# A change to a kernel

A Trainium2 kernel in raw Bass. Each change is traced through the code before it is run; then its result is given, and at the end why.

## The inputs

The reference program's inputs, by name, type and shape:

~~~text
x: float32 [8, 128, 256]
ctx_2048: float32 [8, 128, 256]
mask_BxSxS2_ff0: float32 [8, 128, 128]
mask_BxS2_bk0: bool [8, 128]
g_xattn: float32 [4]
g_ffn: float32 [4]
L0_xattn_ssm_kernel: float32 [16, 256]
L0_xattn_D: float32 [16]
L0_ffn_router_w: float32 [32, 256]
L0_ffn_e_bias: float32 [32]
L0_ffn_W_gate: float32 [32, 256, 128]
L0_ffn_W_up: float32 [32, 256, 128]
L0_ffn_W_down: float32 [32, 128, 256]
L0_ffn_shared_gate: float32 [256, 256]
L0_ffn_shared_up: float32 [256, 256]
L0_ffn_shared_down: float32 [256, 256]
L1_xattn_Wq: float32 [256, 256]
L1_xattn_bq: float32 [256]
L1_xattn_Wkv: float32 [256, 512]
L1_xattn_bkv: float32 [512]
L1_xattn_Wp: float32 [256, 256]
L1_xattn_bp: float32 [256]
L1_ffn_router_w: float32 [16, 256]
L1_ffn_router_bias: float32 [16]
L1_ffn_Wu: float32 [16, 256, 128]
L1_ffn_Wg: float32 [16, 256, 128]
L1_ffn_Wd: float32 [16, 128, 256]
L1_ffn_Su: float32 [1, 256, 256]
L1_ffn_Sg: float32 [1, 256, 256]
L1_ffn_Sd: float32 [1, 256, 256]
L2_xattn_Wq: float32 [256, 256]
L2_xattn_bq: float32 [256]
L2_xattn_Wk: float32 [256, 256]
L2_xattn_bk: float32 [256]
L2_xattn_Wv: float32 [256, 256]
L2_xattn_bv: float32 [256]
L2_ffn_gate_w: float32 [1024, 256]
L2_ffn_gate_b: float32 [1024]
L2_ffn_val_w: float32 [1024, 256]
L2_ffn_val_b: float32 [1024]
L2_ffn_out_w: float32 [256, 1024]
L2_ffn_out_b: float32 [256]
L3_ffn_Wg: float32 [256, 8]
L3_ffn_w1: float32 [8, 256, 1024]
L3_ffn_w2: float32 [8, 1024, 256]
~~~

## The kernel

This version passes the check below. Parts that the changes do not touch are left out, as marked.

~~~python
from contextlib import ExitStack
import concourse.bass as bass
from concourse import mybir
P = 128
NT = 8
T = P * NT
D = 256
DC = D // P
LN_EPS = 1e-5
MAGIC = 12582912.0
F32 = mybir.dt.float32
BF16 = mybir.dt.bfloat16
F16 = mybir.dt.float16
# ... lines 14 to 20 left out
class Chain:
    def __init__(self, eng, sem):
        self.eng, self.sem, self.n = eng, sem, 0
    def mark(self, ins):
        self.n += 1
        return ins.then_inc(self.sem, 1)
    def wait(self):
        self.eng.wait_ge(self.sem, self.n)
    def step(self, ins):
        self.mark(ins)
        self.wait()
def build(nc, A, out):
    ctx = ExitStack()
    sems = {}
    def sem(name):
        if name not in sems:
            sems[name] = ctx.enter_context(nc.semaphore(name))
        return sems[name]
    def sb(name, shape, dt=F32):
        return ctx.enter_context(nc.sbuf_tensor(name, shape, dt))
    with ctx:
        psum = ctx.enter_context(nc.psum_tensor("psum", [P, 8 * 512], F32))
        bank = [psum[:, i * 512:(i + 1) * 512] for i in range(8)]
        x = sb("x", [P, NT, D])
        xn = sb("xn", [P, NT, D])
# ... lines 46 to 49 left out
        identb = sb("identb", [P, P], BF16)
        minus_base = sb("minus_base", [P, P], F16)
        identh = sb("identh", [P, P], F16)
        onesb = sb("onesb", [P, P], BF16)
        gates = sb("gates", [P, 8])
        tg = sb("tg", [P, 8])
# ... lines 56 to 61 left out
        both = sb("both", [P, ARENA + WRING])
        arena = both[:, 0:ARENA]
        wring = both[:, ARENA:ARENA + WRING]
        class Region:
            def __init__(self, buf, size):
                self.buf, self.at, self.size = buf, 0, size
            def f32(self, *shape):
                n = 1
                for s in shape:
                    n *= s
                v = self.buf[:, self.at:self.at + n]
                self.at += n
                assert self.at <= self.size, self.at
                return shaped(v, shape)
            def bf16(self, *shape):
                n = 1
                for s in shape:
                    n *= s
                words = (n + 1) // 2
                v = self.buf[:, self.at:self.at + words].bitcast(BF16)
                self.at += words
                assert self.at <= self.size, self.at
                return shaped(v, shape)
            def f16(self, *shape):
                v = self.bf16(*shape)
                return v.bitcast(F16)
# ... lines 88 to 98 left out
        def merge_stats(seq):
            if unmerged:
                seq.wait()
            for t in unmerged:
                seq.mark(nc.vector.bn_aggr(mv[:, t, :], stats[:, t, :]))
            unmerged.clear()
        def tile_stats(seq, tiles):
            merge_stats(seq)
            for t in tiles:
                seq.mark(nc.vector.bn_stats(stats[:, t, :], x[:, t, :]))
            unmerged.extend(tiles)
# ... lines 110 to 119 left out
        def ln_finish(dve, seq, k, part):
# ... lines 121 to 123 left out
            seq.step(nc.vector.reciprocal(rstd[:, some], std[:, some]))
# ... lines 125 to 127 left out
            for t in range(lo, hi):
                nc.vector.tensor_scalar(xn[:, t, :], x[:, t, :], mv[:, t, 0:1], rstd[:, t:t + 1],
                                        ALU.subtract, ALU.mult).then_inc(sem("xn_ready"), 1)
        def ln_vector(dve, seq, k):
            if k == 0:
                dve.wait_ge(sem("x_loaded"), 16)
                tile_stats(seq, range(NT))
# ... lines 135 to 150 left out
        def evacuate_T(act, dst, blocks, ready, k, only=None):
            for half in range(2) if only is None else (only,):
                for c in range(DC):
                    act.wait_ge(blocks, 4 * k + 2 * half + c + 1)
                    nc.scalar.copy(dst[:, c, half * 512:(half + 1) * 512], bank[2 * half + c][:]).then_inc(ready, 1)
# ... lines 156 to 167 left out
        def ln_tensor(pe, k, between=None):
            transpose_T(pe, xn, sem("xnT_blocks"), lambda t: pe.wait_ge(sem("xn_ready"), NT * k + t + 1), between)
# ... lines 170 to 189 left out
        def l0x_scalar(act):
# ... lines 191 to 193 left out
            nc.scalar.activation(tg[:], gates[:], ACT.Tanh).then_inc(sem("tg_ready"), 1)
            evacuate_T(act, cT, sem("cT_blocks"), sem("cT_ready"), 0)
            def copy_cTr():
                for half in range(2):
                    for c in range(DC):
                        act.wait_ge(sem("cTr_blocks"), 2 * half + c + 1)
                        nc.scalar.copy(cTr[:, c, half * 512:(half + 1) * 512], bank[4 + 2 * half + c]).then_inc(sem("cTr_ready"), 1)
            ln_scalar(act, 0, copy_cTr)
        def l0x_gpsimd(pool):
            nc.gpsimd.memset(ident[:], 0.0).then_inc(sem("pool_consts"), 1)
            nc.gpsimd.memset(identb[:], 0.0).then_inc(sem("pool_consts"), 1)
# ... lines 205 to 210 left out
            nc.gpsimd.affine_select(out=identb[:], in_=identb[:], compare_op=ALU.not_equal, fill=1.0, base=0,
# ... lines 212 to 255 left out
        def l0x_vector(dve, seq):
# ... lines 257 to 274 left out
            for t in range(0, NT, 2):
                if t:
                    seq.wait()
                    tile_stats(seq, (t - 2, t - 1))
                dve.wait_ge(sem("conv_out"), t + 2)
                seq.mark(nc.vector.scalar_tensor_tensor(x[:, t:t + 2, :].rearrange("p a d -> p (a d)"),
                                                        bank[4 + t // 2][:], tg[:, 0:1],
# ... lines 282 to 284 left out
            tile_stats(seq, (NT - 2, NT - 1))
        def added_up(before, **counts):
            return {what: before.get(what, 0) + n for what, n in counts.items()}
        class Moe:
# ... lines 289 to 320 left out
            def sem(self, what):
                return sem(f"moe_{what}")
            def wait(self, eng, what, n):
                eng.wait_ge(self.sem(what), n + self.before.get(what, 0))
# ... lines 325 to 348 left out
            def slots_vector(self, dve, seq, ps):
# ... lines 350 to 353 left out
                seq.mark(nc.vector.scalar_tensor_tensor(self.keep, pos, float(self.C), self.sel, ALU.is_lt, ALU.mult))
                seq.step(nc.vector.scalar_tensor_tensor(self.code, pos, -1.0, bcast(self.code_base[:], 1, NT), ALU.mult, ALU.add))
                seq.mark(nc.vector.tensor_tensor(self.code, self.code, self.keep, ALU.mult))
                seq.step(nc.vector.tensor_tensor(self.wkeep, self.weight, self.keep, ALU.mult))
                for t in range(NT):
                    seq.mark(nc.vector.max(self.code8[:, t, :], self.code[:, t, :]))
                seq.wait()
                seq.step(nc.vector.tensor_copy(self.kcode, self.code8[:, :, 0:K]))
                seq.mark(nc.vector.tensor_scalar(self.kept, self.kcode, 0.0, None, ALU.is_gt))
                seq.step(nc.vector.tensor_scalar(self.slot, self.kcode, -1.0, self.BIG, ALU.mult, ALU.add))
                seq.step(nc.vector.tensor_tensor(self.idx_f, self.slot, self.spare[:], ALU.subtract))
# ... lines 365 to 369 left out
                if self.gathered_slots < self.slots:
                    own_w, own_code = self.last_weight, self.last_code
                    e = self.gathered_slots // self.C
                    seq.mark(nc.vector.tensor_copy(own_code, self.code[:, :, e]))
                    seq.step(nc.vector.tensor_scalar(own_w, self.wkeep[:, :, e], tg[:, self.gate:self.gate + 1], None, ALU.mult))
# ... lines 375 to 379 left out
                seq.step(nc.vector.tensor_scalar(self.kweight, self.kweight, tg[:, self.gate:self.gate + 1], None, ALU.mult))
            def scatter_gpsimd(self, pool):
                self.wait(pool, "idx_ready", 2)
                self.wait(pool, "cleared", 16)
                for t in range(NT):
                    for k in range(self.K):
                        nc.gpsimd.indirect_dma_start(
                            out=self.x_dram[:, :], out_offset=bass.IndirectOffsetOnAxis(ap=self.idx_to[:, t, k:k + 1], axis=0),
                            in_=xn[:, t, :], in_offset=None).then_inc(self.sem("scattered"), 16)
# ... lines 389 to 407 left out
            def rows_scalar(self, act):
                n = 0
                for g0 in range(0, self.blocks, 4):
                    for c in range(DC):
                        self.wait(act, "rowsT_blocks", n + 1)
                        w = min(4, self.blocks - g0) * P
                        nc.scalar.copy(self.rowsT[:, c, g0 * P:g0 * P + w], bank[2 + n % 2][:, 0:w]).then_inc(self.sem("rowsT_ready"), 1)
# ... lines 415 to 428 left out
            def combine_vector(self, dve, first=0, end=None, seq=None):
                end = end or NT * self.K
                n = first
                for t in range(NT):
                    for k in range(self.K):
# ... lines 434 to 441 left out
                        if seq and k == self.K - 1:
                            self.wait(dve, "added", n)
                            tile_stats(seq, (t,))
                self.wait(dve, "added", n)
        class Dense:
            def __init__(self, name, n, gate, w, loaded, hid, scratch, scale=None, earlier=0, ends=False):
                self.name, self.n, self.gate, self.w, self.loaded = name, n, gate, w, loaded
                self.hid, self.scratch, self.scale, self.earlier = hid, scratch, scale, earlier
                self.ends = ends
            def sem(self, what):
                return sem(f"dense_{what}")
            def wait(self, eng, what, n):
                per_chunk = 4 if what in ("down_done", "x_added") else 2
                eng.wait_ge(self.sem(what), n + per_chunk * self.earlier)
# ... lines 456 to 494 left out
            def vector(self, dve, seq):
# ... lines 496 to 503 left out
                def down(m):
                    for v in range(4 * m, 4 * m + 4):
                        t = 2 * (v % 4)
                        if self.ends and m == self.n - 1 and t:
                            self.wait(dve, "x_added", v)
                            tile_stats(seq, (t - 2, t - 1))
# ... lines 510 to 512 left out
                        if self.scale is None:
                            nc.vector.scalar_tensor_tensor(x[:, t:t + 2, :].rearrange("p a d -> p (a d)"), bank[4 + v % 4][:],
                                                           tg[:, self.gate:self.gate + 1],
                                                           x[:, t:t + 2, :].rearrange("p a d -> p (a d)"),
                                                           ALU.mult, ALU.add).then_inc(self.sem("x_added"), 1)
                        else:
                            for i in range(2):
                                ins = nc.vector.scalar_tensor_tensor(x[:, t + i, :], bank[4 + v % 4][:, i * D:(i + 1) * D],
                                                                     self.scale(m, t + i), x[:, t + i, :], ALU.mult, ALU.add)
                                if i == 0:
                                    seq.mark(ins)
# ... lines 524 to 531 left out
                if self.ends:
                    tile_stats(seq, (NT - 2, NT - 1))
# ... lines 534 to 538 left out
        before = sb("before", [P, P], BF16)
# ... lines 540 to 647 left out
        def l0f_scalar(act):
# ... lines 649 to 654 left out
            with act.Fori(0, E0 // RING0) as it:
                for s in range(RING0 + 2):
# ... lines 657 to 662 left out
                    if s >= 2:
                        act.wait_ge(sem("block_down_done"), e - 1)
                        nc.scalar.copy(y0[0:C0, bass.ds(e - 2, 1), :].rearrange("p o d -> p (o d)"), bank[2 + s % 2][0:C0, 0:D])\
# ... lines 666 to 669 left out
        def l0f_vector(dve, seq):
# ... lines 671 to 673 left out
            seq.mark(nc.vector.memset(gval[:, :, NG0:2 * NG0], NONE))
            seq.mark(nc.vector.memset(mval[:, :, E0:E0 + 8], NONE))
# ... lines 676 to 678 left out
            seq.mark(nc.vector.tensor_tensor(hi1, m[:, :, 0], m[:, :, 1], ALU.max))
            seq.mark(nc.vector.tensor_tensor(lo1, m[:, :, 0], m[:, :, 1], ALU.min))
            seq.mark(nc.vector.tensor_tensor(hi2, m[:, :, 2], m[:, :, 3], ALU.max))
            seq.step(nc.vector.tensor_tensor(lo2, m[:, :, 2], m[:, :, 3], ALU.min))
            seq.mark(nc.vector.tensor_tensor(top, hi1, hi2, ALU.max))
            seq.mark(nc.vector.tensor_tensor(mid, hi1, hi2, ALU.min))
# ... lines 685 to 697 left out
            seq.step(nc.vector.reciprocal(wsum, wsum))
# ... lines 699 to 725 left out
        def top_mask(seq, val, top8, rep, n, k, mask):
            for t in range(NT):
                seq.mark(nc.vector.max(top8[:, t, :], val[:, t, 0:n]))
            seq.wait()
            seq.step(nc.vector.memset(top8[:, :, k:8], NONE))
            for t in range(NT):
                seq.mark(nc.vector.match_replace(rep[:, t, :], top8[:, t, :], val[:, t, :], TAKEN))
# ... lines 733 to 747 left out
        v2 = r.f16(NT * D).rearrange("p (t d) -> p t d", t=NT)
# ... lines 749 to 776 left out
        r2 = [r.f16(T) for _ in range(RSLOTS2)]
        scaled2 = [xnT[:, c, 0:T // 2].bitcast(BF16) for c in range(2)]
        rT2 = [r.f16(T) for _ in range(RSLOTS2)]
        o2 = xn[:]
        oT2 = Region(arena, ARENA).f32(DC, T)
        def bf(i):
            return bank[i].bitcast(BF16)
# ... lines 784 to 804 left out
        def l1x_gpsimd(pool):
            nc.gpsimd.memset(minus_base[:], -HALF_BASE).then_inc(sem("small_consts"), 1)
            nc.gpsimd.memset(identh[:], 0.0).then_inc(sem("small_consts"), 1)
            pool.wait_ge(sem("small_consts"), 8)
            nc.gpsimd.affine_select(out=identh[:], in_=identh[:], compare_op=ALU.not_equal, fill=1.0, base=0,
# ... lines 810 to 854 left out
        def l1x_tensor(pe):
# ... lines 856 to 864 left out
            def turn_pairs(src, numbers):
                for n in numbers:
                    if n >= 4:
                        pair_copied(pe, n - 4)
                    for t in range(NT):
                        last = nc.tensor.transpose(bf(4 + n % 4)[:, t * P:(t + 1) * P],
                                                   src[:, t, 2 * (n % 8):2 * (n % 8) + 2, :].rearrange("p a b -> p (a b)"), identb[:])
# ... lines 872 to 879 left out
            for t in range(NT):
                for c in range(DC):
                    last = nc.tensor.transpose(bf(t // 4)[:, (t % 4 * DC + c) * P:(t % 4 * DC + c + 1) * P],
                                               vi2[:, c, t * P:(t + 1) * P], identb[:])
# ... lines 884 to 899 left out
            def turn(n):
# ... lines 901 to 903 left out
                for j in range(NT):
                    last = nc.tensor.transpose(bank[7].bitcast(F16)[:, j * P:(j + 1) * P], r2[n % RSLOTS2][:, j * P:(j + 1) * P], identh[:])
# ... lines 906 to 938 left out
        def l1x_values_scalar(act):
            act.wait_ge(sem("l1x_loaded"), L1X_LOADS)
            for f in range(DC):
                for half in range(2):
                    act.wait_ge(sem("v2_done"), 2 * f + half + 1)
                    nc.scalar.activation(vT2[:, f, half * 512:(half + 1) * 512], bank[2 * f + half], ACT.Identity,
                                         bias=bv2[:, f:f + 1]).then_inc(sem("vf2_ready"), 1)
        def l1x_scalar(act):
            kd = kf2.rearrange("p t (h d) -> p (t h) d", h=H2)
            ka = ka2.rearrange("p t h r -> p (t h) r")
            for i in range(2):
                act.wait_ge(sem("kd2_ready"), i + 1)
                nc.scalar.copy(ka[:, :, i * HD2:(i + 1) * HD2], kd).then_inc(sem("ka2_high"), 1)
            def copy_pairs(numbers):
                for n in numbers:
                    act.wait_ge(sem("qkT2_blocks"), n + 1)
                    if n < H2 // 2:
                        nc.scalar.copy(kT2[:, n, :], bf(4 + n % 4)).then_inc(sem("qkT2_ready"), 1)
                    else:
                        nc.scalar.copy(qz2[0:ROWS, 0, n % 8, :], bf(4 + n % 4)[0:ROWS]).then_inc(sem("qkT2_ready"), 1)
            ln_scalar(act, 2, lambda: copy_pairs(range(4)))
            copy_pairs(range(4, H2 // 2))
            for b in range(2):
                act.wait_ge(sem("v2_blocks"), b + 1)
                nc.scalar.copy(v2[:, 4 * b:4 * b + 4, :].rearrange("p t d -> p (t d)"), bf(b)).then_inc(sem("v2_ready"), 1)
            copy_pairs(range(H2 // 2, H2))
            def exp(n):
# ... lines 966 to 969 left out
                nc.scalar.activation(e2[:, n % ESLOTS2, :], scores_at(n), ACT.Exp, bias=bias2[:, n:n + 1],
                                     scale=s2[:, t * H2 + h:t * H2 + h + 1], accum_out=zs2[:, h, t:t + 1]).then_inc(sem("e2_ready"), 1)
            def copy_T(n):
# ... lines 973 to 975 left out
                nc.scalar.copy(rT2[n % RSLOTS2], bank[7].bitcast(F16)).then_inc(sem("rT2_copied"), 1)
# ... lines 977 to 982 left out
            for half in range(2):
                for c in range(DC):
                    act.wait_ge(sem("oT2_blocks"), 2 * half + c + 1)
                    nc.scalar.activation(oT2[:, c, half * 512:(half + 1) * 512], bank[2 * half + c], ACT.Copy,
                                         scale=sv2[:, c:c + 1]).then_inc(sem("oT2_ready"), 1)
        def l1x_values_vector(dve, seq):
# ... lines 989 to 991 left out
            seq.step(nc.vector.reciprocal(isv2[:], sv2[:]))
            for c in range(DC):
                seq.mark(nc.vector.tensor_scalar(vT2[:, c, :], vT2[:, c, :], isv2[:, c:c + 1], MAGIC, ALU.mult, ALU.add))
            seq.wait()
            nc.vector.tensor_scalar(vi2, vT2, MAGIC, None, ALU.subtract).then_inc(sem("vi2_ready"), 1)
        def take2(dve, seq, j, dst, first, n, banks=4):
            for b in range(banks):
                dve.wait_ge(sem("qk2_done"), n + b + 1)
                seq.mark(nc.vector.tensor_tensor(dst[:, 2 * b:2 * b + 2, :], bank[first + b].rearrange("p (a d) -> p a d", a=2),
# ... lines 1001 to 1003 left out
        def steps2(seq, src, am, s, inv, scale):
            seq.step(nc.vector.tensor_reduce(am, src.rearrange("p t (h d) -> p (t h) d", h=H2), AX.X, ALU.max, apply_absolute_value=True))
            seq.step(nc.vector.tensor_scalar(s, am, scale / 127.0, 1e-8, ALU.mult, ALU.max))
            seq.step(nc.vector.reciprocal(inv, s))
            if scale != 1.0:
                seq.step(nc.vector.tensor_scalar(inv, inv, scale, None, ALU.mult))
# ... lines 1010 to 1012 left out
        def round2(src):
            flat = src.rearrange("p t d -> p (t d)")
            return nc.vector.tensor_scalar(flat, flat, MAGIC, MAGIC, ALU.add, ALU.subtract)
        def combine0_vector(dve, seq):
            k3 = kf2.rearrange("p t (h d) -> p (t h) d", h=H2)
            ka = ka2.rearrange("p t h r -> p (t h) r")
            def part(i):
                dve.wait_ge(sem("ka2_high"), i + 1)
                dve.wait_ge(sem("kd2_ready"), i + 1)
                return nc.vector.tensor_tensor(k3 if i == 0 else ka[:, :, 2 * HD2:3 * HD2], k3,
                                               ka[:, :, i * HD2:(i + 1) * HD2], ALU.subtract)
            meanwhile = (
                (2, lambda: seq.mark(nc.vector.memset(ka[:, :, 3 * HD2:ROWS], 0.0))),
# ... lines 1026 to 1040 left out
        def l1x_vector(dve, seq):
            ln_vector(dve, seq, 2)
            for half in range(2):
                four, some = slice(4 * half, 4 * half + 4), slice(4 * half * H2, (4 * half + 4) * H2)
                qf = qf2[:, four, :]
                take2(dve, seq, 0, qf, 2 * half, 4 + 2 * half, 2)
                steps2(seq, qf, am2[:, some], s2[:, some], is2[:, some], HD2 ** -0.5)
                seq.mark(nc.vector.tensor_scalar(ns2[:, some], s2[:, some], -1.0, None, ALU.mult))
                seq.step(times2(qf, is2[:, some]))
                seq.step(round2(qf))
                nc.vector.tensor_copy(qa2[:, four, :, 0:3 * HD2].rearrange("p t h (a d) -> p (t h) a d", a=3),
                                      bcast(qf.rearrange("p t (h d) -> p (t h) d", h=H2), 2, 3)).then_inc(sem("qa2_ready"), 1)
            for n in range(H2):
                if n >= H2 // 2:
                    dve.wait_ge(sem("qkT2_blocks"), n + 1)
                    nc.vector.tensor_copy(qz2[ROWS:P, 1, n % 8, :], bf(4 + n % 4)[ROWS:P]).then_inc(sem("qT2_ready"), 1)
# ... lines 1057 to 1063 left out
            def scale_out(g):
# ... lines 1065 to 1067 left out
                seq.step(nc.vector.reciprocal(rz2[:, some, :], zs2[:, some, :]))
# ... lines 1069 to 1073 left out
            def copy_T(n):
# ... lines 1075 to 1077 left out
                nc.vector.tensor_copy(rT2[n % RSLOTS2], bank[7].bitcast(F16)).then_inc(sem("rT2_copied"), 1)
# ... lines 1079 to 1092 left out
            for b in range(4):
                if b:
                    seq.wait()
                    tile_stats(seq, (2 * b - 2, 2 * b - 1))
# ... lines 1097 to 1101 left out
                seq.mark(nc.vector.scalar_tensor_tensor(x[:, 2 * b:2 * b + 2, :].rearrange("p a d -> p (a d)"), bank[4 + b],
                                                        tg[:, 1:2], x[:, 2 * b:2 * b + 2, :].rearrange("p a d -> p (a d)"),
                                                        ALU.mult, ALU.add))
            seq.wait()
            tile_stats(seq, (NT - 2, NT - 1))
        def small_softmax_vector(dve, seq, n, E, ps, shifted, probs, mx, total):
# ... lines 1108 to 1110 left out
            nc.vector.tensor_tensor(shifted, lg, bcast(mx, 2, E), ALU.subtract).then_inc(sem("router_shifted"), 1)
            dve.wait_ge(sem("router_exp"), n)
            seq.step(nc.vector.tensor_reduce(total, probs, AX.X, ALU.add))
            seq.step(nc.vector.reciprocal(total, total))
# ... lines 1115 to 1172 left out
            def sem(self, what):
                return sem(f"moe_{what}")
            def wait(self, eng, what, n):
                eng.wait_ge(self.sem(what), n + self.before.get(what, 0))
# ... lines 1177 to 1279 left out
        def l1f_scalar(act):
# ... lines 1281 to 1283 left out
            def copy_rows(b):
# ... lines 1285 to 1287 left out
                nc.scalar.copy(xT3[:, b % 4].rearrange("p c t -> p (c t)"), bank[2 + b % 2][:, 0:DC * P]).then_inc(moe3.sem("rowsT_ready"), 1)
# ... lines 1289 to 1299 left out
        def l1f_vector(dve, seq):
# ... lines 1301 to 1303 left out
            seq.mark(nc.vector.memset(val3[:, :, E3:E3 + 8], NONE))
            seq.mark(nc.vector.memset(scan3[:, :, 0:8], 0.0))
# ... lines 1306 to 1311 left out
            seq.step(nc.vector.reciprocal(total3, total3))
            seq.step(nc.vector.scalar_tensor_tensor(weight3, weight3, tg[:, 5:6], bcast(total3, 2, E3), ALU.mult, ALU.mult))
# ... lines 1314 to 1318 left out
            seq.step(nc.vector.tensor_scalar(first[:, 8:], first[:, 8:], MAGIC, MAGIC, ALU.add, ALU.subtract))
# ... lines 1320 to 1325 left out
            for t in range(NT):
                seq.mark(nc.vector.max(code3_8[:, t, :], code3[:, t, :]))
# ... lines 1328 to 1355 left out
            for n in range(NT * K3):
# ... lines 1357 to 1362 left out
                if k:
                    moe3.wait(dve, "added", n + 1)
                    tile_stats(seq, (t,))
# ... lines 1366 to 1370 left out
        def l1f_gpsimd(pool):
            moe3.wait(pool, "idx_ready", 1)
            moe3.wait(pool, "cleared", 16 * 16)
            for t in range(NT):
                for k in range(K3):
                    nc.gpsimd.indirect_dma_start(
                        out=moe3.x_dram[:, :], out_offset=bass.IndirectOffsetOnAxis(ap=idx3[:, t, k:k + 1], axis=0),
                        in_=xn[:, t, :], in_offset=None).then_inc(moe3.sem("scattered"), 16)
# ... lines 1379 to 1388 left out
        HID = 4 * D
# ... lines 1390 to 1397 left out
        biasT5 = r.bf16(2, HID)
        bias5 = sb("bias5", [P, 2, HID // P])
        bias5_left = sb("bias5_left", [P, 2, HID // P])
        bias5_parts = sb("bias5_parts", [P, PARTS5, 2, HID // P], BF16)
        bias5_dram = nc.dram_tensor("bias5_dram", [PARTS5, 2, HID], BF16)
        bout5 = r.f32(D)
# ... lines 1404 to 1414 left out
        class Attention:
            def __init__(self, name, gate, q, k, v, earlier):
                self.name, self.gate, self.q, self.k, self.v, self.earlier = name, gate, q, k, v, earlier
            def sem(self, what):
                return sem(f"attn_{what}")
            def wait(self, eng, what, n):
                per_run = NT if what in ("p_ready", "out_done") else 2
                eng.wait_ge(self.sem(what), n + per_run * self.earlier)
# ... lines 1423 to 1440 left out
            def scalar(self, act):
                for b in range(NT):
                    self.wait(act, "nmax_ready", b // 4 + 1)
                    nc.scalar.activation(p4[:, b, :], s4[:, b, :], ACT.Exp, bias=nmax4[:, b:b + 1],
                                         accum_out=sum4[:, b:b + 1]).then_inc(self.sem("p_ready"), 1)
                for i in range(2):
                    self.wait(act, "p_blocks", i + 1)
                    nc.scalar.copy(pT4[:, 4 * i:4 * i + 4, :].rearrange("p b q -> p (b q)"), bank[6 + i]).then_inc(self.sem("pT_ready"), 1)
            def vector(self, dve, seq, mask, offset=None, valid=None):
                for i in range(2):
                    four = slice(4 * i, 4 * i + 4)
                    self.wait(dve, "scores_done", i + 1)
                    seq.step(nc.vector.scalar_tensor_tensor(s4[:, four, :], bank[4 + i].rearrange("p (b k) -> p b k", b=4), D ** -0.5,
                                                            mask[:, four, :], ALU.mult, ALU.add if offset is None else ALU.mult))
                    if offset is not None:
                        seq.step(nc.vector.tensor_tensor(s4[:, four, :], s4[:, four, :], offset[:, four, :], ALU.add))
                    nc.vector.tensor_reduce(nmax4[:, four], s4[:, four, :], AX.X, ALU.max, negate=True).then_inc(self.sem("nmax_ready"), 1)
                self.wait(dve, "p_ready", NT)
                seq.step(nc.vector.reciprocal(coef4, sum4))
                seq.step(nc.vector.tensor_scalar(coef4, coef4, tg[:, self.gate:self.gate + 1], None, ALU.mult))
                if valid is not None:
                    seq.step(nc.vector.tensor_tensor(coef4, coef4, valid, ALU.mult))
                for b in range(NT):
                    if b and b % 2 == 0:
                        seq.wait()
                        tile_stats(seq, (b - 2, b - 1))
                    self.wait(dve, "out_done", b // 2 * 2 + 2)
                    seq.mark(nc.vector.scalar_tensor_tensor(x[:, b, :], bank[b // 2][:, b % 2 * D:(b % 2 + 1) * D], coef4[:, b:b + 1],
                                                            x[:, b, :], ALU.mult, ALU.add))
                seq.wait()
                tile_stats(seq, (NT - 2, NT - 1))
# ... lines 1472 to 1487 left out
            pe.wait_ge(sem("l2x_loaded"), L2X_LOADS)
            for half in range(2):
                pe.wait_ge(sem("xnT_ready"), 16 + 2 * half + 2)
                for j in range(2):
                    for f in range(DC):
                        for c in range(DC):
                            last = nc.tensor.matmul(bank[4 - 4 * half + 2 * j + f], wx4[:, j, c, f * P:(f + 1) * P],
                                                    xnT[:, c, half * 512:(half + 1) * 512], start=(c == 0), stop=(c == DC - 1))
                        last.then_inc(sem("qk4_done"), 1)
            for t in range(NT):
                if t % 2 == 0:
                    pe.wait_ge(sem("qk4_ready"), 5 + t // 2)
                ps = bank[t // 2][:, t % 2 * D:(t % 2 + 1) * D]
                nc.tensor.matmul(ps, first_row[:], bv4[:], start=True, stop=False)
                for c in range(DC):
                    last = nc.tensor.matmul(ps, xnT[:, c, t * P:(t + 1) * P], wx4[:, 2, c, :], start=False, stop=(c == DC - 1))
                if t % 2:
                    last.then_inc(sem("v4_done"), 1)
            pe.wait_ge(sem("qk4_ready"), 8)
            pe.wait_ge(sem("v4_ready"), 4)
            attn4.tensor(pe)
        def l2x_scalar(act):
            ln_scalar(act, 4)
            act.wait_ge(sem("l2x_loaded"), L2X_LOADS)
            for half in range(2):
                for j, dst in enumerate((qT4, kT4)):
                    for f in range(DC):
                        act.wait_ge(sem("qk4_done"), 4 * half + 2 * j + f + 1)
                        nc.scalar.activation(dst[:, f, half * 512:(half + 1) * 512], bank[4 - 4 * half + 2 * j + f], ACT.Identity,
                                             bias=bqk4[:, j, f:f + 1]).then_inc(sem("qk4_ready"), 1)
            for b in range(4):
                act.wait_ge(sem("v4_done"), b + 1)
                nc.scalar.copy(v4[:, 2 * b:2 * b + 2, :].rearrange("p t d -> p (t d)"), bank[b]).then_inc(sem("v4_ready"), 1)
            attn4.scalar(act)
        def l2x_vector(dve, seq):
            ln_vector(dve, seq, 4)
            ternary_vector(dve, seq)
            dve.wait_ge(sem("l2x_loaded"), L2X_LOADS)
            attn4.vector(dve, seq, mask4)
        HC = HID // P
        NW = DC * HID
        w5 = wring[:, 0:3 * NW].rearrange("p (j n) -> p j n", j=3)
        wabs5 = sb("wabs5", [P, 3])
        gam5 = sb("gam5", [P, 3])
        igam5 = sb("igam5", [P, 3])
# ... lines 1533 to 1539 stand in the diff
        inv5_f = r.f32(NT, 2)
        inv5_left = r.f32(NT, 2)
        inv5_parts = r.bf16(PARTS5, NT, 2)
        inv5 = r.bf16(NT, 2, PARTS5, PARTS5)
        invT5 = r.bf16(T)
        sx5 = r.f32(2, NT)
        r = Region(arena, 14 * 1024)
        r.at = 10 * 1024
        w5q = r.bf16(3, NW)
# ... lines 1549 to 1560 stand in the diff
        def l2f_sync(sp):
            sp.wait_ge(sem("bias5_split"), 3)
            for i in range(PARTS5):
                sp.dma_start(bias5_dram[i].rearrange("j (p n) -> p j n", p=P), bias5_parts[:, i]).then_inc(sem("l2f_bias_loaded"), 16)
            sp.dma_start(bout5, A["l2_out_b"].rearrange("(o n) -> o n", o=1).to_broadcast([P, D])).then_inc(sem("l2f_bias_loaded"), 16)
            sp.wait_ge(sem("l2f_bias_loaded"), 16 * 6)
            for j in range(2):
                for a in range(PARTS5):
                    row = ROWS5 * j + PARTS5 * a
                    sp.dma_start(biasT5[row:row + PARTS5, j, :], bias5_dram[:, j, :]).then_inc(sem("l2f_bias_loaded"), 16)
        BIAS5_LOADS = 16 * 12
        def split3(seq, part, left, src):
            seq.step(nc.vector.tensor_copy(part(0), src))
            seq.step(nc.vector.tensor_tensor(left, src, part(0), ALU.subtract))
            seq.step(nc.vector.tensor_copy(part(1), left))
            seq.step(nc.vector.tensor_tensor(left, left, part(1), ALU.subtract))
            return nc.vector.tensor_copy(part(2), left)
        def bias5_vector(dve, seq):
            dve.wait_ge(sem("l2f_bias_loaded"), 32)
            split3(seq, lambda i: bias5_parts[:, i], bias5_left[:], bias5[:]).then_inc(sem("bias5_split"), 1)
        def l2f_sync2(sp):
            block_wait(sp, "y_ready", NB3)
            for j, name in enumerate(("l2_gate_w", "l2_val_w", "l2_out_w")):
                sp.dma_start(w5[:, j, :].rearrange("p (c n) -> p c n", n=HID if j < 2 else D),
                             A[name].rearrange("(c p) n -> p c n", p=P)).then_inc(sem(f"ring_loaded{4 + j}"), 16)
        def wabs_scalar(act):
            for j in range(3):
                act.wait_ge(sem(f"ring_loaded{4 + j}"), RING0_LOADS + 16)
                if j:
                    act.wait_ge(sem("wabs_done"), j)
                nc.scalar.activation(wjunk5, w5[:, j, :], ACT.Abs, accum_out=wabs5[:, j:j + 1]).then_inc(sem("wabs_done"), 1)
        def wsum_tensor(pe):
            pe.wait_ge(sem("wabs_done"), 3)
            pe.wait_ge(sem("small_consts"), 6)
            block_wait(pe, "h_ready", NB3)
            nc.tensor.matmul(bank[0][:, 0:3], onesf[:], wabs5[:], start=True, stop=True).then_inc(sem("wsum_done"), 1)
        def ternary_vector(dve, seq):
            dve.wait_ge(sem("gam5_ready"), 1)
            for j in range(3):
                seq.mark(nc.vector.tensor_scalar(w5[:, j, :], w5[:, j, :], igam5[:, j:j + 1], 1.0, ALU.mult, ALU.min))
            seq.wait()
            for j in range(3):
                seq.mark(nc.vector.tensor_scalar(w5[:, j, :], w5[:, j, :], -1.0, MAGIC, ALU.max, ALU.add))
            seq.wait()
            for j in range(3):
# ... lines 1606 to 1617 stand in the diff
            pe.wait_ge(sem("xqT5_ready"), 3)
            pe.wait_ge(sem("w5q_ready"), 2)
            pe.wait_ge(sem("l2f_bias_loaded"), BIAS5_LOADS)
            def up(t):
                for j in range(2):
                    if t:
                        pe.wait_ge(sem(("silu5_ready", "h5_made")[j]), t)
                    for half in range(2):
                        cols = slice(half * 512, (half + 1) * 512)
                        nc.tensor.matmul(bank[2 * j + half], invT5[:, t * P:(t + 1) * P], biasT5[:, j, cols],
                                         start=True, stop=False)
                        for c in range(DC):
                            last = nc.tensor.matmul(bank[2 * j + half], xqT5[:, c, t * P:(t + 1) * P],
                                                    w5q[:, j, c * HID + half * 512:c * HID + (half + 1) * 512],
                                                    start=False, stop=(c == DC - 1))
                    last.then_inc(sem("up5_done"), 1)
            def turn(t):
                pe.wait_ge(sem("hq5_ready"), t + 1)
# ... lines 1636 to 1642 stand in the diff
                if t == 0:
                    pe.wait_ge(sem("w5q_ready"), 3)
                if t >= 2:
                    pe.wait_ge(sem("y5_ready"), t - 1)
                for c in range(HC):
                    last = nc.tensor.matmul(bank[6 + t % 2][:, 0:D], hqT5[:, t % 2, c * P:(c + 1) * P],
                                            w5q[:, 2, c * D:(c + 1) * D], start=(c == 0), stop=(c == HC - 1))
                last.then_inc(sem("down5_done"), 1)
            for t in range(NT + 3):
                if t < NT:
                    up(t)
                if 2 <= t < NT + 2:
                    turn(t - 2)
                if t >= 3:
                    down(t - 3)
        def l2f_scalar(act):
# ... lines 1659 to 1665 stand in the diff
            for t in range(NT + 2):
                if t < NT:
                    act.wait_ge(sem("up5_done"), 2 * t + 1)
                    if t >= 2:
                        act.wait_ge(sem("h5_made"), t - 1)
                    nc.scalar.activation(g5[:, t % 2, :], psum[:, 0:HID], ACT.Silu, scale=sx5[:, 0, t:t + 1]).then_inc(sem("silu5_ready"), 1)
                if t >= 2:
# ... lines 1673 to 1684 stand in the diff
            nc.vector.reciprocal(igam5[:], gam5[:]).then_inc(sem("gam5_ready"), 1)
        def l2f_vector(dve, seq):
            ln_vector(dve, seq, 5)
            dve.wait_ge(sem("xn_ready"), NT * 6)
            dve.wait_ge(sem("gam5_ready"), 1)
            for half in range(2):
                four = slice(4 * half, 4 * half + 4)
                seq.step(nc.vector.tensor_reduce(gx5[:, four], xn[:, four, :], AX.X, ALU.max, apply_absolute_value=True))
# ... lines 1693 to 1701 stand in the diff
                seq.mark(nc.vector.tensor_scalar(inv5_f[:, :, j], igx5, igam5[:, j:j + 1], None, ALU.mult))
            seq.wait()
            split3(seq, lambda i: inv5_parts[:, i], inv5_left, inv5_f).then_inc(sem("vector_steps"), 1)
            seq.n += 1
            seq.wait()
            nc.vector.tensor_copy(inv5, bcast(inv5_parts.rearrange("p a t j -> p t j a"), 4, PARTS5)).then_inc(sem("xq5_ready"), 1)
            def hidden(t):
                i = t % 2
                dve.wait_ge(sem("silu5_ready"), t + 1)
                dve.wait_ge(sem("up5_done"), 2 * t + 2)
                if t >= 2:
                    dve.wait_ge(sem("hq5_ready"), t - 1)
                nc.vector.scalar_tensor_tensor(h5[:, i, :], psum[:, HID:2 * HID], sx5[:, 1, t:t + 1], g5[:, i, :], ALU.mult, ALU.mult)\
                  .then_inc(sem("h5_made"), 1)
# ... lines 1716 to 1749 stand in the diff
            nc.gpsimd.memset(biasT5, 0.0).then_inc(sem("bias5_split"), 1)
            pool.wait_ge(sem("l2x_loaded"), L2X_LOADS)
            nc.gpsimd.tensor_copy(mask6.rearrange("p b k -> p (b k)"), mask6u).then_inc(sem("mask6_steps"), 1)
            pool.wait_ge(sem("mask6_steps"), 1)
            nc.gpsimd.tensor_scalar(off6, mask6, -1.0, 1e30, ALU.add, ALU.mult).then_inc(sem("mask6_steps"), 1)
        def l3x_tensor(pe):
            ln_tensor(pe, 6)
            attn6.tensor(pe, 20)
        def l3x_scalar(act):
            ln_scalar(act, 6)
            attn6.scalar(act)
        def l3x_vector(dve, seq):
            ln_vector(dve, seq, 6)
            dve.wait_ge(sem("mask6_steps"), 2)
            seq.step(nc.vector.tensor_reduce(valid6, mask6, AX.X, ALU.max))
            attn6.vector(dve, seq, mask6, off6, valid6)
        E7, K7, C7, FF7 = 8, 2, 320, 1024
        FC7 = FF7 // P
        JT7 = [(0, P), (P, P), (2 * P, C7 - 2 * P)]
        rw7 = sb("rw7", [P, DC, E7])
        WN7 = DC * FF7 + FC7 * D
        w7 = wring[:, 0:2 * WN7].rearrange("p (s n) -> p s n", s=2)
        r = Region(arena, ARENA)
        LAST7 = E7 - 1
        moe7 = Moe("moe7", E7, K7, C7, 7, r.f32(E7 * C7 // P, D), r, 0, earlier=moe3, gathered_slots=LAST7 * C7)
        probs7 = r.f32(NT, E7)
        shifted7 = r.f32(NT, E7)
        mx7 = r.f32(NT)
        total7 = r.f32(NT)
        val7 = r.f32(NT, E7 + 8)
        top7 = r.f32(NT, 8)
        rep7 = r.f32(NT, E7 + 8)
        h7 = r.f32(2, FC7, C7)
        y7 = r.f32(2, 3, D)
        own7 = r.f32(3, T)
        moe7.diag = r.f32(NT, P)
        moe7.last_code = r.f32(NT)
        moe7.last_weight = r.f32(NT)
        own7_code = sb("own7_code", [P, 3])
        def l3f_sync(sp):
            sp.wait_ge(sem("small_loaded"), 16 * 5)
            sp.dma_start(rw7[:], A["l3_router"].rearrange("(c p) e -> p c e", p=P)).then_inc(sem("small_loaded"), 16)
            moe7.clear_rows(sp)
        def l3f_sync2(sp):
            sp.wait_ge(sem("down5_done"), NT)
# ... lines 1795 to 1861 left out
        def l3f_scalar(act):
# ... lines 1863 to 1872 left out
            for j, (lo, n) in enumerate(JT7):
                act.wait_ge(sem("down7_done"), 3 * LAST7 + j + 1)
                nc.scalar.copy(y7[0:n, LAST7 % 2, j, :], bank[4 + j][0:n, 0:D]).then_inc(sem("y7_last"), 1)
        def l3f_vector(dve, seq):
            ln_vector(dve, seq, 7)
            small_softmax_vector(dve, seq, 2, E7, bank[4], shifted7, probs7, mx7, total7)
            seq.mark(nc.vector.memset(val7[:, :, E7:E7 + 8], NONE))
# ... lines 1880 to 1901 left out
                for t in (2 * b, 2 * b + 1):
                    nc.vector.scalar_tensor_tensor(x[:, t, :], bank[b][:, t % 2 * D:(t % 2 + 1) * D], moe7.last_weight[:, t:t + 1],
                                                   x[:, t, :], ALU.mult, ALU.add).then_inc(sem("x_final"), 1)
        def l3f_gpsimd(pool):
            moe7.constants(pool)
            nc.gpsimd.iota(own7_code[:], pattern=[[-P, 3]], base=int(Moe.BIG) - LAST7 * C7, channel_multiplier=-1,
                           allow_small_or_imprecise_dtypes=True).then_inc(moe7.sem("consts"), 1)
        def l3f_gpsimd2(pool):
            moe7.scatter_gpsimd(pool)
            for e in range(LAST7):
                i = e % 2
                pool.wait_ge(sem("y7_ready"), 3 * e + 3)
                pool.dma_start(moe7.y_dram[e * C7:e * C7 + 2 * P, :].rearrange("(j p) d -> p j d", p=P), y7[:, i, 0:2, :])\
                    .then_inc(sem(f"y7_stored{i}"), 16)
                pool.dma_start(moe7.y_dram[e * C7 + 2 * P:(e + 1) * C7, :], y7[0:C7 - 2 * P, i, 2, :])\
                    .then_inc(sem(f"y7_stored{i}"), 16)
            pool.wait_ge(sem("y7_stored0"), 32 * (E7 // 2))
            pool.wait_ge(sem("y7_stored1"), 32 * (E7 // 2 - 1))
            moe7.gather_gpsimd(pool)
        block = ctx.enter_context(nc.Block())
        @block.sync
        def _(sp):
            l0x_sync(sp)
            l0f_sync(sp)
            l1x_sync(sp)
            l0f_sync2(sp)
            l2f_bias_sync(sp)
            l1f_sync(sp)
            l1f_sync2(sp)
            l2f_sync2(sp)
            l2x_sync(sp)
            l2x_sync2(sp)
            l2f_sync(sp)
            l3f_sync(sp)
            l3f_sync2(sp)
            for b in range(4):
                tiles = slice(2 * b, 2 * b + 2)
                sp.wait_ge(sem("x_final"), 2 * b + 2)
                sp.dma_start(out[tiles].rearrange("b s d -> s b d"), x[:, tiles, :]).then_inc(sem("out_stored"), 16)
            sp.wait_ge(sem("out_stored"), 64)
        @block.gpsimd
        def _(pool):
            l0x_gpsimd(pool)
            l0f_gpsimd(pool)
            l0f_gpsimd2(pool)
            l1x_gpsimd(pool)
# ... lines 1948 to 1953 stand in the diff
        def _(act):
            l0x_scalar(act)
            l0f_scalar(act)
            l1x_scalar(act)
            l1f_scalar(act)
            l2x_scalar(act)
            l2f_scalar(act)
            l3x_scalar(act)
            l3f_scalar(act)
        @block.tensor
        def _(pe):
            l0x_tensor(pe)
            l0f_tensor(pe)
            l1x_tensor(pe)
            l1f_tensor(pe)
            l2x_tensor(pe)
            l2f_tensor(pe)
            l3x_tensor(pe)
            l3f_tensor(pe)
        @block.vector
        def _(dve):
            seq = Chain(dve, sem("vector_steps"))
            l0x_vector(dve, seq)
            l0f_vector(dve, seq)
            l1x_vector(dve, seq)
            l1f_vector(dve, seq)
            l2x_vector(dve, seq)
            l2f_vector(dve, seq)
            l3x_vector(dve, seq)
            l3f_vector(dve, seq)
def kernel(**inputs):
    import numpy as np
    import concourse.bacc as bacc
    from concourse.bass_utils import run_bass_kernel_spmd
    def tr(name):
        return np.ascontiguousarray(np.asarray(inputs[name]).T)
    def same(name):
        return np.ascontiguousarray(inputs[name])
    def columns(b):
        return np.ascontiguousarray(b.reshape(-1, P).T)
    def chunks(w):
        return w.reshape(D, -1, P).transpose(1, 0, 2)
    def packed(a, b, down):
        n = a.shape[0]
        parts = [w.reshape(n, DC, P, P).transpose(0, 2, 1, 3).reshape(n, P, DC * P) for w in (a, b)]
        return np.ascontiguousarray(np.concatenate([*parts, down], axis=2))
# ... lines 2000 to 2031 left out
~~~

## The check

Each version is built for the chip and then run in the instruction-level simulator with its race detector on. The run must end, and the outputs must be finite and agree with the reference within bounds. A version can fail by a data race, a semaphore race, a deadlock, NaN or inf, wrong values, a read of memory that it has not written, or a refusal by the build. The simulator fills memory that was never written with NaN and refuses most reads of bytes that still belong to an earlier tile.

## Change 1, to the kernel above

~~~diff
--- before.py
+++ after.py
@@ -1533,7 +1533,7 @@
         r = Region(arena, ARENA)
         r.at = 14 * 1024
         wjunk5 = r.f32(NW)
-        xq5 = r.bf16(NT, D)
+        xq5 = r.f16(NT, D)
         xqT5 = r.bf16(DC, T)
         gx5 = r.f32(NT)
         igx5 = r.f32(NT)
@@ -1549,12 +1549,13 @@
         r = Region(arena, 10 * 1024)
         g5 = r.f32(2, HID)
         h5 = r.f32(2, HID)
-        hq5 = r.bf16(2, HID)
+        hq5 = r.f16(2, HID)
         hqT5 = r.bf16(2, HID)
         gh5 = r.f32(2)
         igh5 = r.f32(2)
         so5 = r.f32(4)
-        y5 = r.f32(2, D)
+        tbout5 = r.f32(D)
+        SIGNED_BASE = 1536.0
         def l2f_bias_sync(sp):
             for j in range(2):
                 sp.dma_start(bias5[:, j, :], A[("l2_gate_b", "l2_val_b")[j]].rearrange("(p n) -> p n", p=P)).then_inc(sem("l2f_bias_loaded"), 16)
@@ -1606,12 +1607,13 @@
                 nc.vector.tensor_scalar(w5q[:, j, :], w5[:, j, :], MAGIC, None, ALU.subtract).then_inc(sem("w5q_ready"), 1)
         def l2f_tensor(pe):
             for n in range(2):
-                pe.wait_ge(sem("xq5_ready"), n + 1)
                 for t in range(4):
+                    pe.wait_ge(sem("xq5_ready"), 4 * n + t + 1)
                     for c in range(DC):
-                        last = nc.tensor.transpose(bf(n)[:, (c * 4 + t) * P:(c * 4 + t + 1) * P], xq5[:, 4 * n + t, c * P:(c + 1) * P], identb[:])
+                        last = nc.tensor.transpose(bank[n].bitcast(F16)[:, (c * 4 + t) * P:(c * 4 + t + 1) * P],
+                                                   xq5[:, 4 * n + t, c * P:(c + 1) * P], identh[:])
                 last.then_inc(sem("xqT5_blocks"), 1)
-            pe.wait_ge(sem("xq5_ready"), 3)
+            pe.wait_ge(sem("xq5_ready"), NT + 1)
             for t in range(NT):
                 last = nc.tensor.transpose(bf(2)[0:2 * ROWS5, t * P:(t + 1) * P], inv5[:, t].rearrange("p j a b -> p (j a b)"), identb[:])
             last.then_inc(sem("xqT5_blocks"), 1)
@@ -1636,7 +1638,7 @@
                 if t >= 2:
                     pe.wait_ge(sem("hqT5_ready"), t - 1)
                 for c in range(HC):
-                    last = nc.tensor.transpose(bf(4 + t % 2)[:, c * P:(c + 1) * P], hq5[:, t % 2, c * P:(c + 1) * P], identb[:])
+                    last = nc.tensor.transpose(bank[4 + t % 2].bitcast(F16)[:, c * P:(c + 1) * P], hq5[:, t % 2, c * P:(c + 1) * P], identh[:])
                 last.then_inc(sem("hqT5_blocks"), 1)
             def down(t):
                 pe.wait_ge(sem("hqT5_ready"), t + 1)
@@ -1659,7 +1661,8 @@
             ln_scalar(act, 5)
             for n in range(2):
                 act.wait_ge(sem("xqT5_blocks"), n + 1)
-                nc.scalar.copy(xqT5[:, :, n * 512:(n + 1) * 512], bf(n).rearrange("p (c t) -> p c t", c=DC)).then_inc(sem("xqT5_ready"), 1)
+                nc.scalar.activation(xqT5[:, :, n * 512:(n + 1) * 512], bank[n].bitcast(F16).rearrange("p (c t) -> p c t", c=DC),
+                                     ACT.Copy, bias=-SIGNED_BASE).then_inc(sem("xqT5_ready"), 1)
             act.wait_ge(sem("xqT5_blocks"), 3)
             act.wait_ge(sem("bias5_split"), 3)
             nc.scalar.copy(invT5[0:2 * ROWS5, :], bf(2)[0:2 * ROWS5, :]).then_inc(sem("xqT5_ready"), 1)
@@ -1673,12 +1676,13 @@
                     act.wait_ge(sem("hqT5_blocks"), t - 1)
                     if t >= 4:
                         act.wait_ge(sem("down5_done"), t - 3)
-                    nc.scalar.copy(hqT5[:, t % 2, :], bf(4 + t % 2)).then_inc(sem("hqT5_ready"), 1)
+                    nc.scalar.activation(hqT5[:, t % 2, :], bank[4 + t % 2].bitcast(F16), ACT.Copy, bias=-SIGNED_BASE).then_inc(sem("hqT5_ready"), 1)
                 if 1 <= t <= NT:
-                    act.wait_ge(sem("h5_shifted"), t)
+                    act.wait_ge(sem("igh5_ready"), t)
                     if t >= 3:
                         act.wait_ge(sem("hqT5_blocks"), t - 2)
-                    nc.scalar.activation(hq5[:, (t - 1) % 2, :], h5[:, (t - 1) % 2, :], ACT.Copy, bias=-MAGIC).then_inc(sem("hq5_ready"), 1)
+                    nc.scalar.activation(hq5[:, (t - 1) % 2, :], h5[:, (t - 1) % 2, :], ACT.Copy, bias=SIGNED_BASE,
+                                         scale=igh5[:, (t - 1) % 2:(t - 1) % 2 + 1]).then_inc(sem("hq5_ready"), 1)
         def gam_vector(dve, seq):
             dve.wait_ge(sem("wsum_done"), 1)
             seq.step(nc.vector.tensor_scalar(gam5[:], bank[0][:, 0:3], 1.0 / (D * HID), 1e-5, ALU.mult, ALU.max))
@@ -1693,9 +1697,8 @@
                 seq.step(nc.vector.tensor_scalar(gx5[:, four], gx5[:, four], 1e-5, 1.0 / 127.0, ALU.max, ALU.mult))
                 seq.step(nc.vector.reciprocal(igx5[:, four], gx5[:, four]))
                 for t in range(4 * half, 4 * half + 4):
-                    seq.mark(nc.vector.tensor_scalar(xn[:, t, :], xn[:, t, :], igx5[:, t:t + 1], MAGIC, ALU.mult, ALU.add))
-                seq.wait()
-                nc.vector.tensor_scalar(xq5[:, four, :], xn[:, four, :], MAGIC, None, ALU.subtract).then_inc(sem("xq5_ready"), 1)
+                    nc.vector.tensor_scalar(xq5[:, t, :], xn[:, t, :], igx5[:, t:t + 1], SIGNED_BASE,
+                                            ALU.mult, ALU.add).then_inc(sem("xq5_ready"), 1)
             for j in range(2):
                 seq.mark(nc.vector.tensor_scalar(sx5[:, j, :], gx5, gam5[:, j:j + 1], None, ALU.mult))
             for j in range(2):
@@ -1716,34 +1719,35 @@
                 dve.wait_ge(sem("h5_made"), t + 1)
                 seq.step(nc.vector.tensor_reduce(gh5[:, i:i + 1], h5[:, i, :], AX.X, ALU.max, apply_absolute_value=True))
                 seq.step(nc.vector.tensor_scalar(gh5[:, i:i + 1], gh5[:, i:i + 1], 1e-5, 1.0 / 127.0, ALU.max, ALU.mult))
-                seq.step(nc.vector.reciprocal(igh5[:, i:i + 1], gh5[:, i:i + 1]))
-                seq.mark(nc.vector.tensor_scalar(so5[:, t % 4:t % 4 + 1], gh5[:, i:i + 1], gam5[:, 2:3], None, ALU.mult))
-                nc.vector.tensor_scalar(h5[:, i, :], h5[:, i, :], igh5[:, i:i + 1], MAGIC, ALU.mult, ALU.add).then_inc(sem("h5_shifted"), 1)
+                nc.vector.reciprocal(igh5[:, i:i + 1], gh5[:, i:i + 1]).then_inc(sem("igh5_ready"), 1)
+                seq.mark(nc.vector.tensor_scalar(so5[:, t % 4:t % 4 + 1], gh5[:, i:i + 1], gam5[:, 2:3], tg[:, 6:7], ALU.mult, ALU.mult))
             def output(t):
                 i = t % 2
                 dve.wait_ge(sem("down5_done"), t + 1)
-                nc.vector.scalar_tensor_tensor(y5[:, i, :], bank[6 + i][:, 0:D], so5[:, t % 4:t % 4 + 1], bout5, ALU.mult, ALU.add)\
+                dve.wait_ge(sem("bout5_added"), t + 1)
+                seq.wait()
+                nc.vector.scalar_tensor_tensor(x[:, t, :], bank[6 + i][:, 0:D], so5[:, t % 4:t % 4 + 1], x[:, t, :], ALU.mult, ALU.add)\
                   .then_inc(sem("y5_ready"), 1)
-            def output_end(t):
-                dve.wait_ge(sem("y5_ready"), t + 1)
-                seq.mark(nc.vector.scalar_tensor_tensor(x[:, t, :], y5[:, t % 2, :], tg[:, 6:7], x[:, t, :], ALU.mult, ALU.add))
             dve.wait_ge(sem("l2f_bias_loaded"), BIAS5_LOADS)
             for t in range(NT + 3):
                 if t < NT:
                     hidden(t)
                 if t >= 3:
                     output(t - 3)
-                if t >= 4:
-                    seq.wait()
-                    tile_stats(seq, (t - 4,))
-                if t == 8:
+                if t >= 3:
+                    dve.wait_ge(sem("y5_ready"), t - 2)
+                    tile_stats(seq, (t - 3,))
+                if t == 7:
                     ln_begin(dve, seq, 6, 0)
-                if t >= 3:
-                    output_end(t - 3)
                 if t == 9:
                     ln_finish(dve, seq, 6, 0)
-            seq.wait()
-            tile_stats(seq, (NT - 1,))
+        def l2f_gpsimd(pool):
+            pool.wait_ge(sem("l2f_bias_loaded"), BIAS5_LOADS)
+            pool.wait_ge(sem("xq5_ready"), NT)
+            nc.gpsimd.tensor_scalar(tbout5, bout5, tg[:, 6:7], None, ALU.mult).then_inc(sem("mask6_steps"), 1)
+            pool.wait_ge(sem("mask6_steps"), 3)
+            for t in range(NT):
+                nc.gpsimd.tensor_tensor(x[:, t, :], x[:, t, :], tbout5, ALU.add).then_inc(sem("bout5_added"), 1)
         def l3x_gpsimd(pool):
             pool.wait_ge(sem("xn_ready"), NT * 5)
             nc.gpsimd.memset(invT5, 0.0).then_inc(sem("bias5_split"), 1)
@@ -1948,6 +1952,7 @@
             l1x_rounds_gpsimd(pool)
             l1f_gpsimd(pool)
             l3x_gpsimd(pool)
+            l2f_gpsimd(pool)
             l3f_gpsimd(pool)
             l3f_gpsimd2(pool)
         @block.scalar
~~~

### Trace

**Step 1. Hunks in order.**
- `xq5` becomes `r.f16(NT, D)`.
- `hq5` becomes `r.f16(2, HID)`; `y5` (512 words) is replaced by `tbout5` (256 words); `SIGNED_BASE = 1536.0` is new.
- PE xq transposes: waits on `xq5_ready` go per tile; output is `bank[n]` as F16, with `identh`; the later wait becomes `NT + 1`.
- PE `turn`: banks 4 and 5 as F16, with `identh`.
- ACT: `xqT5` and `hqT5` are made by Copy with bias -1536. `hq5` is made by Copy with bias 1536 and scale `igh5`, after `igh5_ready`.
- DVE quantisation: eight `tensor_scalar` writes straight to `xq5`, each incrementing `xq5_ready`.
- DVE hidden/output: `igh5_ready` replaces `h5_shifted`; `so5` also takes `tg[:, 6:7]`; `output` writes `x` directly after `bout5_added`; statistics and `ln_begin` move.
- Pool: new `l2f_gpsimd` makes `tbout5` and adds it to `x`. It is called between `l3x_gpsimd` and `l3f_gpsimd`.

**Step 2. Number format.** Is 1536+q exact in fp16? In [1024, 2048) fp16 spacing is 1, and |q| ≤ about 127 gives 1409 to 1663, inside the range. 1536 is even, so ties go to even as with MAGIC. The fp32 sum rounds first at 2^-13, so only values that close to a half can move by one quantum. Subtracting 1536 leaves integers of at most 127, exact in bf16. A transpose by identity moves fp16 values unchanged. Values hold.

**Step 3. Operand rules.** The transposes have F16 input, F16 identity and F16 output, the form already used at `bank[7].bitcast(F16)`. The xq output is 8·128 halves = 2 KiB, one bank; `turn` writes 8·128 halves, likewise one bank. Pairs are aligned and of unit step, so the Trainium skill's PSUM section on 2-byte transposes puts each element at its own address. ACTIVATE takes scale and bias as immediates or pointers, so `scale=igh5[...]` with a constant bias fits. Pool touches `x`, `tbout5`, `bout5` and `tg`, all SBUF. Both scalars of the `so5` op are fp32 columns.

**Step 4. `xq5_ready` counts.** Half 0 posts 1..4, half 1 posts 5..8, and the `inv5` copy posts 9. PE waits 1, 2, 3, 4 for n=0, 5..8 for n=1, then `NT + 1` = 9. The printed old waits (1, 2, 3) are all replaced. All increments come from DVE, a strict FIFO queue. Each `xq5` op reads `igx5`, which a `seq.step` has waited for. The removed `seq.wait()` guarded the in-place `xn` intermediate, which no longer exists; `sx5` reads `gx5`, which is stepped.

**Step 5. Banks 0 and 1.** Could PE now write bank 0 while an old reader is active? The first `xq5_ready` follows `dve.wait_ge(sem("xn_ready"), NT * 6)` and the stepped reduce, hence after attn4's `x` additions that read banks 0 to 3. ACT reads bank n only after `xqT5_blocks` n+1, posted after the fourth tile's transposes. The spread in time touches no bank under read.

**Step 6. Hidden path.** t=0: `h5_made` 1, reduce, scale, reciprocal posts `igh5_ready` 1; ACT at its t=1 waits 1 and reads `h5[0]` and `igh5[0]`. t=2: DVE waits `hq5_ready` 1 before rewriting slot 0 of `h5`, and hence of `igh5`. t=7: `igh5_ready` 8 is awaited at ACT t=8, which also waits `hqT5_blocks` 6, covering slot 1 of `hq5` (tile 5). `gh5` slot reuse: `so5` of t-2 is marked, and hidden(t-1)'s steps wait past it. No stale slot remains.

**Step 7. Output path.** Does `so5` get read too early, as it is only marked? `seq.wait()` sits inside `output` before the read. Slot t%4 is rewritten by hidden(t+4), after `dve.wait_ge(sem("y5_ready"), t - 2)` in the iteration of output(t). Iteration 3 runs output(0), giving `y5_ready` 1, and waits 1; iteration 7 gives 5; iteration 10 gives 8. PE down(t≥2) waits `y5_ready` t-1, so output(t-2) has read the same bank. Algebra: x + tg·bout + bank·gh·gam·tg equals the old tg·(bank·so + bout) + x.

**Step 8. Pool on `x`.** What could still read `x` when Pool adds? Layer norm 5 does, on DVE and possibly in unseen lines. `xq5_ready` 8 is posted only after DVE waited `xn_ready` 48, by which time every `xn` tile had been produced from `x`. Earlier `x` writes precede the statistics. In the other direction, output(t) waits `bout5_added` t+1; tile 0 waits 1 and tile 7 waits 8. Vector and Pool are ordered both ways.

**Step 9. `tbout5`.** It is written by Pool, posting `mask6_steps` 3, and Pool waits 3 before reading it. `bout5` arrival: `l2f_bias_loaded` totals 2+4+6 = 12 DMAs = 192 = `BIAS5_LOADS`, and all are required. Can `mask6_steps` ≥ 2 in l3x be met wrongly? The third increment comes from a later Pool instruction; each core finishes its share of the off6 op first, so an instruction needing all cores cannot complete ahead of it. DVE by then has also waited `bout5_added` 8, which follows the wait for 3.

**Step 10. Bytes of `tbout5`.** Offset is 2048+2048+1024+1024+2+2+4 = 6152 to 6408 words, inside old `y5` (6152 to 6664). It is written earlier than `y5` was. Attn4's buffers are finished by then, since DVE consumed all `out_done` counts before layer norm 5. The layout of the mask and attention regions is left out, but long-lived data there would already have met `y5`. After the loop, attn6 writes scores on DVE only after all eight additions.

**Step 11. Cycles.** Pool waits for bias loads, which SP issues after `bias5_split` 3; Pool's two increments of it are in `l3x_gpsimd`, called before. `xq5_ready` 8 needs no later Pool work. `l3f_gpsimd` is merely delayed; layer 7 needs it later. `ln_finish` at t=9 needs ACT past its last `hqT5` copy, which needs `hqT5_blocks` 8 and `down5_done` 6; down(5) needs `y5_ready` 4, posted at DVE t=6. No cycle.

**Step 12. Statistics.** At t=7 `tile_stats(seq, (4,))` merges tile 3 and then `ln_begin` runs, exactly the state the old t=8 had. Tile 7 is taken at t=10, replacing the tail. The bodies of `ln_begin` and `ln_finish` are left out, but their input state is equal.

**Step 13. Weighing.** No fault followed from the printed lines. The riskiest new access is Pool's in-place addition to `x`, closed by `pool.wait_ge(sem("xq5_ready"), NT)` before and `dve.wait_ge(sem("bout5_added"), t + 1)` after. Remaining doubt lies in left-out region layouts and builder details. The forecast is a pass.

Verdict before the run: it passes the check (chance of passing: 85 in 100).

### Result

The version passed the check.

## Why change 1 passed

A near version failed with a data race:

~~~text
RaceCondition: Single-core race (core 0)
WRITE(both) without proper synchronization with prior op WRITE(both) which is Pool instruction #292, but this WRITE is only synchronized with Pool instructions through #255.
Prior Instruction I-1566 :  PL TensorScalarPtr wait:S[l2f_bias_loaded]>=192 out=[dt.float32@both_set+6152:[[35840, 128], [1, 256]]] in=[dt.float32@both_set+23808:[[35840, 128], [1, 256]], dt.float32@tg_set+6:[[8, 128], [1, 1]]] op0=AluOpType.mult reverse0=False op1=AluOpType.bypass reverse1=False apply_transpose=False is_tensor_scalar_addr=False is_scalar_tensor_tensor=False is_tensor_tensor_scan=False negate_second_output=False  update:S[mask6_steps]++1
[cut]
~~~

From that version to this one:

~~~diff
--- before.py
+++ after.py
@@ -1744,7 +1744,7 @@
         def l2f_gpsimd(pool):
             pool.wait_ge(sem("l2f_bias_loaded"), BIAS5_LOADS)
+            pool.wait_ge(sem("xq5_ready"), NT)
             nc.gpsimd.tensor_scalar(tbout5, bout5, tg[:, 6:7], None, ALU.mult).then_inc(sem("mask6_steps"), 1)
             pool.wait_ge(sem("mask6_steps"), 3)
-            pool.wait_ge(sem("xq5_ready"), NT)
             for t in range(NT):
                 nc.gpsimd.tensor_tensor(x[:, t, :], x[:, t, :], tbout5, ALU.add).then_inc(sem("bout5_added"), 1)
~~~

The easiest break is the write of `tbout5`. It takes arena words 6152 to 6407, early, from the Pool queue. Before it, `l3x_gpsimd` waits for `xn_ready` at 40, `l2x_loaded` and Pool's own `mask6_steps` at 1, and `l2f_gpsimd` then waits for `l2f_bias_loaded` at 192. None of these printed waits shows that layer 4's attention has finished with the arena.

In the passing version `pool.wait_ge(sem("xq5_ready"), NT)` stands before that `tensor_scalar`. The eighth count comes from DVE, after all of `attn4.vector` and after `dve.wait_ge(sem("xn_ready"), NT * 6)`.

The near version had the wait only after the write, so it guarded the additions to `x` but not `tbout5`. Its message names exactly this instruction: a Pool write at `both_set+6152`, 256 elements, waiting on `l2f_bias_loaded` at 192 and raising `mask6_steps`. Another WRITE of `both` was synchronized with Pool only through #255, not #292. That second write is cut off; it is likely a layer-4 attention buffer, whose layout is left out. The deciding rule comes from the message: two writes of the same bytes from different engines need an order by waits. Moving one line supplied it. The chip is not run.

The trace in hindsight. The forecast was right. Step 10 is nearest the deciding place: its offset, 6152 to 6408, agrees with the message, and it asks whether attention is finished. It argues that DVE consumed all `out_done` counts, yet omits the line that carries this to Pool, the `xq5_ready` wait before `tbout5`. Step 9 skips that wait too, and step 13 ranks the addition to `x` as riskiest, though the near version already had that guarded. One claim is too strong: step 12 says that the input state of `ln_begin` and `ln_finish` is equal. That holds for `ln_begin`, but at `ln_finish` in t=9 tile 6 is now the unmerged one, where before it was tile 5. Step 10 rested on a left-out layout ("would already have met `y5`"), and step 12 on the left-out bodies of `ln_begin` and `ln_finish`. The result settles both for the simulator.

To carry over. When a buffer in a shared arena is replaced by one written earlier and from another engine, check that a wait for the region's previous users stands before its first write, not only before the later work that reads it.
